# A change to a kernel

A Trainium2 kernel in raw Bass. Each change is traced through the code before it is run; then its result is given, and at the end why.

## The inputs

The reference program's inputs, by name, type and shape:

~~~text
L0_attn_x: float32 [8, 512, 128]
L0_attn_ln0_g: float32 [128]
L0_attn_ln0_b: float32 [128]
L0_attn_ln1_g: float32 [128]
L0_attn_ln1_b: float32 [128]
L0_attn_time_decay: float32 [128]
L0_attn_time_first: float32 [128]
L0_attn_tm_k: float32 [128]
L0_attn_tm_v: float32 [128]
L0_attn_tm_r: float32 [128]
L0_attn_Wk: float32 [128, 128]
L0_attn_Wv: float32 [128, 128]
L0_attn_Wr: float32 [128, 128]
L0_attn_Wo: float32 [128, 128]
L0_attn_cm_k: float32 [128]
L0_attn_cm_r: float32 [128]
L0_attn_Wck: float32 [128, 512]
L0_attn_Wcv: float32 [512, 128]
L0_attn_Wcr: float32 [128, 128]
L0_ffn_ln1_g: float32 [128]
L0_ffn_ln1_b: float32 [128]
L0_ffn_ln2_g: float32 [128]
L0_ffn_ln2_b: float32 [128]
L0_ffn_Wq: float32 [128, 128]
L0_ffn_Wk: float32 [128, 128]
L0_ffn_Wv: float32 [128, 128]
L0_ffn_Wo: float32 [128, 128]
L0_ffn_Wg: float32 [128, 8]
L0_ffn_W1: float32 [8, 128, 512]
L0_ffn_b1: float32 [8, 512]
L0_ffn_W2: float32 [8, 512, 128]
L0_ffn_b2: float32 [8, 128]
~~~

## The kernel

This version passes the check below. Parts that the changes do not touch are left out, as marked.

~~~python
from contextlib import ExitStack
import concourse.bass as bass
from concourse import mybir
F32 = mybir.dt.float32
F32R = mybir.dt.float32r
U32 = mybir.dt.uint32
ALU = mybir.AluOpType
ACT = mybir.ActivationFunctionType
AX_X = mybir.AxisListType.X
P = 128
EPS = 1e-5
VEC = ["L0_attn_ln0_g", "L0_attn_ln0_b", "L0_attn_ln1_g", "L0_attn_ln1_b", "L0_attn_time_decay",
# ... lines 13 to 18 left out
        self.sem, self.per, self.start = handle, per, start
    def at(self, b, k):
        return b * self.per + (k + self.start)
    def due(self, b, k):
        return not isinstance(b, int) or self.at(b, k) > self.start
class Chain:
    def __init__(self, engine, handle, per):
        self.engine, self.sem, self.per = engine, handle, per
    def begin(self, b, k=0):
        self.b, self.k = b, k
    def step(self, instruction):
        self.k += 1
        instruction.then_inc(self.sem, 1)
    def wait(self):
        self.engine.wait_ge(self.sem, self.b * self.per + self.k)
    def link(self, instruction):
        self.step(instruction)
        self.wait()
    def end(self):
        assert self.k == self.per, (self.sem, self.k, self.per)
def build(nc, t, out):
    x = t["L0_attn_x"]
    B, T, C = x.shape
# ... lines 42 to 54 left out
    with ExitStack() as ctx:
# ... lines 56 to 88 left out
        D = sb("D", [P, T])
# ... lines 90 to 93 left out
        V = sb("V", [P, T])
        R = sb("R", [P, T])
        PP = sb("PP", [P, T + 1])
        EE = sb("EE", [P, 4, T])
        EV = sb("EV", [P, T])
        AA = sb("AA", [P, T + 1])
        BB = sb("BB", [P, T + 1])
        N2 = K
        D1 = D
        DD = EV
        N1 = EV
        GT = MV
        Y1 = sb("Y1", [P, NT, C])
        KK = EE
# ... lines 108 to 170 left out
        USES = ["kt2", "qt2", "kt3", "qt3", "q2_1", "wo", "xc", "kk0", "kk1", "q2_2", "kk2", "kk3", "rr", "kv", "zh", "k",
                "kt0", "q2_3", "q", "ZA", "qt0", "K", "V", "R", "kt1", "qt1", "q2_0", "v"]
# ... lines 173 to 197 left out
        exps_ready = sig("exps_ready")
        r_ready = sig("r_ready")
        n2_ready = sig("n2_ready")
        bb_ready = sig("bb_ready")
        d1_ready = sig("d1_ready")
# ... lines 203 to 239 left out
        dve_h, dve_a, dve_c = sem("dve_h"), sem("dve_a"), sem("dve_c")
# ... lines 241 to 248 left out
        def apart(engine):
# ... lines 250 to 252 left out
            if engine is nc.gpsimd:
                engine.tensor_tensor(unread, half[:, 0:1], half[:, 0:1], ALU.mult)
# ... lines 255 to 258 left out
        def roles(tail, head, core, post, first=FIRST):
# ... lines 260 to 272 left out
        def extras(s, *parts):
            for b, table in parts:
                if b is not None:
                    for step in table.get(s, ()):
                        step(b)
# ... lines 278 to 312 left out
        def _(pool):
# ... lines 314 to 322 left out
            pool.memset(AA[:, 0:1], 0.0).then_inc(s_const, 1)
            pool.memset(BB[:, 0:1], 0.0).then_inc(s_const, 1)
# ... lines 325 to 331 left out
            own_a = Chain(pool, pool_a, 8)
            own_c = Chain(pool, pool_c, 1)
            def rstd(own, mv, rs, both):
                var = mv[:, :, 1]
                own.link(pool.tensor_scalar(rs[:, 1, :], var, EPS, None, ALU.add))
# ... lines 337 to 339 left out
                own.link(last)
                own.link(pool.tensor_tensor(rs[:, 1, :], rs[:, 0, :], rs[:, 0, :], ALU.mult))
                own.step(pool.tensor_tensor(rs[:, 1, :], rs[:, 1, :], var, ALU.mult))
                own.wait()
                apart(pool)
                own.link(pool.tensor_scalar(rs[:, 1, :], rs[:, 1, :], EPS, None, ALU.add))
                own.link(pool.tensor_tensor(rs[:, 2, :], rs[:, 1, :], half[:, :], ALU.pow))
                return pool.tensor_tensor(rs[:, 3, :], rs[:, 2, :], rs[:, 0, :], ALU.mult)
# ... lines 348 to 350 left out
            def head_norm(b):
                own_h.begin(b)
# ... lines 353 to 356 left out
            def head_shift(b):
                shift(b, "ZA").then_inc(hd_ready.sem, 1)
            def head_sigmoid(b):
                pool.wait_ge(a_taken, use(b, "R") + 1)
                apart(pool)
                pool.tensor_scalar(R[:, :], R[:, :], 0.5, 0.5, ALU.mult, ALU.add).then_inc(r_ready.sem, 1)
            def side(b):
                pool.wait_ge(exps_ready.sem, exps_ready.at(b, 1))
                pool.tensor_tensor(N2[:, :], EE[:, 3, :], V[:, :], ALU.mult).then_inc(n2_ready.sem, 1)
            def wkv_out(b):
                own_a.begin(b)
                pool.wait_ge(bb_ready.sem, bb_ready.at(b, 1))
                own_a.link(pool.tensor_tensor(D1[:, :], EE[:, 2, :], BB[:, 0:T], ALU.mult))
                pool.tensor_tensor(D1[:, :], D1[:, :], EE[:, 3, :], ALU.add).then_inc(d1_ready.sem, 1)
            def residual(b):
                pool.wait_ge(za_ready.sem, za_ready.at(b, 1))
                pool.tensor_tensor(Y1[:, :, :], Y1[:, :, :], X[:, :, :], ALU.add).then_inc(y1x_ready.sem, 1)
            def sigmoid(b):
                pool.wait_ge(a_taken, use(b, "rr") + 1)
                apart(pool)
                pool.tensor_scalar(RT[:, :, :], RT[:, :, :], 0.5, 0.5, ALU.mult, ALU.add).then_inc(rt_ready.sem, 1)
            def norm_1(b):
                own_a.begin(b, 1)
                pool.wait_ge(a_stats.sem, a_stats.at(b, 1))
                apart(pool)
                rstd(own_a, mvA, rsA, False).then_inc(a_rstd.sem, 1)
            def tail_shift(b):
                shift(b, "xc").then_inc(d_ready.sem, 1)
            def square(b):
                for f in range(NF):
                    pool.wait_ge(a_taken, use(b, f"kk{f}") + 1)
                    pool.tensor_tensor(KK[:, f, :], KK[:, f, :], KK[:, f, :], ALU.mult).then_inc(kk_ready.sem, 1)
            def norm_2(b):
                own_a.begin(b, 2)
                pool.wait_ge(a_stats.sem, a_stats.at(b, 2))
                apart(pool)
                rstd(own_a, mvA, rsA, True).then_inc(a_rstd.sem, 1)
                own_a.end()
            def residual_2(b):
                pool.wait_ge(a_rstd.sem, a_rstd.at(b, 2))
                apart(pool)
                for c in range(NT):
                    last = pool.tensor_scalar(Z1[:, c, :], X1[:, c, :], mvA[:, c, 0:1], rsA[:, 0, c:c + 1],
                                              ALU.subtract, ALU.mult)
                last.then_inc(z1_ready.sem, 1)
            def keep(b):
                pool.wait_ge(z1_ready.sem, z1_ready.at(b, 1))
                if y_taken.due(b - 1, 1):
                    pool.wait_ge(y_taken.sem, y_taken.at(b - 1, 1))
                pool.tensor_tensor(XZ[:, :, :], X1[:, :, :], Z1[:, :, :], ALU.add)
                pool.tensor_scalar(Z1b[:, :, :], Z1[:, :, :], 1.0, None, ALU.mult).then_inc(kept.sem, 1)
            def c_norm(b):
                own_c.begin(b)
                pool.wait_ge(c_stats.sem, c_stats.at(b, 1))
                apart(pool)
                rstd(own_c, mvC, rsC, False).then_inc(c_rstd.sem, 1)
                own_c.end()
            def c_split(b):
# ... lines 415 to 421 stand in the diff
            def turn(*elements):
                for s, tail, head, core, post, past in roles(*elements):
                    for at in (s, s + 0.5):
                        extras(at, (post, POST), (core, CORE), (tail, TAIL), (head, HEAD))
            over(pool, turn)
        @block.scalar
        def _(act):
            act.wait_ge(s_colT, 1)
            act.activation(cols[:, :], psA[:, 0:NV + E * NF], ACT.Copy).then_inc(s_cols, 1)
            act.wait_ge(s_cols, 1)
            act.activation(wdec[:, :], col["L0_attn_time_decay"], ACT.Exp).then_inc(s_dec, 1)
            act.wait_ge(s_const, N_CONST)
            act.activation(idle_act[:, :], half[:, 0:1], ACT.Copy).then_inc(h_taken.sem, 1)
            def affine(dst, src, g, c):
                return act.activation(dst, src, ACT.Identity, bias=col[c], scale=col[g])
            def head_rows(b):
                act.wait_ge(a_full, use(b, "ZA") + 1)
                affine(XA[:, 1:T + 1], psA[:, :], "L0_attn_ln0_g", "L0_attn_ln0_b").then_inc(a_taken, 1)
            def head_k(b):
                act.wait_ge(a_full, use(b, "K") + 1)
                act.activation(K[:, :], psA[:, :], ACT.Copy).then_inc(a_taken, 1)
            def head_v(b):
                act.wait_ge(a_full, use(b, "V") + 1)
                act.activation(V[:, :], psA[:, :], ACT.Copy).then_inc(a_taken, 1)
            def head_r(b):
                act.wait_ge(a_full, use(b, "R") + 1)
                act.activation(R[:, :], psA[:, :], ACT.Tanh, scale=0.5).then_inc(a_taken, 1)
            def wkv_exps(b):
                act.wait_ge(args_ready.sem, args_ready.at(b, 1))
                act.activation(EE[:, :, :], EE[:, :, :], ACT.Exp).then_inc(exps_ready.sem, 1)
            def rows_1(b):
                act.wait_ge(a_full, use(b, "xc") + 1)
                affine(XA[:, 1:T + 1], psA[:, :], "L0_attn_ln1_g", "L0_attn_ln1_b").then_inc(a_taken, 1)
            def relu(f):
                def step(b):
                    act.wait_ge(a_full, use(b, f"kk{f}") + 1)
                    act.activation(KK[:, f, :], psA[:, :], ACT.Relu).then_inc(a_taken, 1)
                return step
            def receptance(b):
                act.wait_ge(a_full, use(b, "rr") + 1)
                act.activation(RT[:, :, :], tokens(psA[:, :]), ACT.Tanh, scale=0.5).then_inc(a_taken, 1)
            def rows_2(b):
                act.wait_ge(a_full, use(b, "zh") + 1)
                affine(HT[:, :], psA[:, :], "L0_ffn_ln1_g", "L0_ffn_ln1_b").then_inc(a_taken, 1)
            def split_k(b):
                act.wait_ge(a_full, use(b, "k") + 1)
                act.activation(KA[:, :, :, 0:DH].bitcast(F32R), heads(psA[:, :]), ACT.Copy).then_inc(hi_ready.sem, 1)
                act.wait_ge(hi_ready.sem, hi_ready.at(b, 1))
                act.activation(KA[:, :, :, 2 * DH:RS], KA[:, :, :, 0:DH], ACT.Copy).then_inc(hi_copied.sem, 1)
            def split_q(b):
                act.wait_ge(a_full, use(b, "q") + 1)
                act.activation(QA[:, :, :, 0:DH].bitcast(F32R), heads(psA[:, :]), ACT.Copy).then_inc(hi_ready.sem, 1)
                act.wait_ge(hi_ready.sem, hi_ready.at(b, 2))
                act.activation(QA[:, :, :, DH:2 * DH], QA[:, :, :, 0:DH], ACT.Copy).then_inc(hi_copied.sem, 1)
            def take_kt(g):
                def step(b):
                    act.wait_ge(a_full, use(b, f"kt{g}") + 1)
                    act.activation(KT[:, g, :], psA[:, :], ACT.Copy).then_inc(a_taken, 1)
                return step
            def take_qt(g):
                def step(b):
                    act.wait_ge(a_full, use(b, f"qt{g}") + 1)
                    act.activation(Q1[:, g, :], psA[:, :], ACT.Copy).then_inc(a_taken, 1)
                return step
            def take_v(b):
                if v_full.due(b, 0):
                    act.wait_ge(v_full.sem, v_full.at(b, 0))
                act.wait_ge(a_full, use(b, "v") + 1)
                act.activation(VA[:, :, :, 0:DH], heads(psA[:, :]), ACT.Copy).then_inc(a_taken, 1)
            def q2(b, g):
                act.wait_ge(a_full, use(b, f"q2_{g}") + 1)
                act.activation(Q2[:, g % 2, :], psA[:, :], ACT.Copy).then_inc(a_taken, 1)
            def exps(b, g, c, j):
                n = g * NT * G + c * G + j
                if j == 0 and v_full.due(b, g * NT + c - 1):
                    act.wait_ge(v_full.sem, v_full.at(b, g * NT + c - 1))
                act.wait_ge(t_full.sem, t_full.at(b, n + 1))
                act.activation(PT[:, (c % 2) * G + j, :], psT[:, n % 2, :], ACT.Exp,
                               scale=SCALE).then_inc(t_taken.sem, 1)
            def c_ctx(b):
                act.wait_ge(x_full.sem, x_full.at(b, X_CTX + 1))
                act.activation(CXT[:, :], psX[:, :], ACT.Copy).then_inc(x_taken.sem, 1)
            def c_norm(b):
                act.wait_ge(x_full.sem, x_full.at(b, X_ROWS + 1))
                affine(MH[:, :], psX[:, :], "L0_ffn_ln2_g", "L0_ffn_ln2_b")
                affine(MT[:, :], psX[:, :], "L0_ffn_ln2_g", "L0_ffn_ln2_b").then_inc(x_taken.sem, 1)
            def c_gate(b):
                act.wait_ge(x_taken.sem, x_taken.at(b, X_LOGITS + 1))
                act.activation(EX[:, :, :], EX[:, :, :], ACT.Exp).then_inc(ex_ready.sem, 1)
            def c_gate_t(b):
                act.wait_ge(x_full.sem, x_full.at(b, X_GATE + 1))
                act.activation(WTT, psX[0:E, :], ACT.Copy).then_inc(x_taken.sem, 1)
            def gelu(b, e, f):
                if f == 0 and y_full.due(b, e - 1):
                    act.wait_ge(y_full.sem, y_full.at(b, e - 1))
                act.wait_ge(h_full.sem, h_full.at(b, e * NF + f + 1))
# ... lines 518 to 524 stand in the diff
            def turn(*elements):
                for s, tail, head, core, post, past in roles(*elements):
                    g, k = divmod(s, PER)
                    for i in range(2):
                        extras(s + i / 2, (post, POST), (core, CORE), (head, HEAD), (tail, TAIL))
                        if k < NT and core is not None:
                            exps(core, g, k, 2 * i)
                            exps(core, g, k, 2 * i + 1)
                        if k >= NT and post is not None:
                            gelu(post, 2 * g + (k - NT) // 2, (k - NT) % 2 * 2 + i)
                        if k == 5 and i == 0:
                            nxt = core if g + 1 < NG else tail
                            if nxt is not None:
                                q2(nxt, (g + 1) % NG)
                    if s == SLOTS - 1 and core is not None:
                        c_ctx(core)
            over(act, turn)
        @block.tensor
        def _(pe):
            pe.wait_ge(s_ident, 2)
            pe.wait_ge(s_vec, N_VEC)
            pe.transpose(psA[:, 0:NV + E * NF], rows[:, :], ident[0:NV + E * NF, 0:NV + E * NF]).then_inc(s_colT, 1)
            pe.wait_ge(s_cols, 1)
            pe.wait_ge(s_const, N_CONST)
            pe.wait_ge(s_sq, N_SQ)
            def transposes(dst, src):
                for c in range(NT):
                    last = pe.transpose(chunk(dst, c), src[:, c, :], ident[:, :])
                return last
            def to_tokens(dst, src, w):
                for c in range(NT):
                    last = pe.matmul(chunk(dst, c), chunk(src, c), w, start=True, stop=True)
                return last
            def head_rows(b):
                pe.wait_ge(zh_ready.sem, zh_ready.at(b, 1))
                if not isinstance(b, int) or b > 0:
                    pe.wait_ge(a_taken, use(b, "ZA"))
                transposes(psA, ZA).then_inc(a_full, 1)
            def head_k(b):
                pe.wait_ge(hmix_ready.sem, hmix_ready.at(b, 1))
                pe.wait_ge(a_taken, use(b, "K"))
                pe.matmul(psA[:, :], sq["L0_attn_Wk"][:, :], MK[:, :], start=True, stop=True).then_inc(a_full, 1)
            def head_v(b):
                pe.wait_ge(hmix_ready.sem, hmix_ready.at(b, 2))
                pe.wait_ge(a_taken, use(b, "V"))
                pe.matmul(psA[:, :], sq["L0_attn_Wv"][:, :], MV[:, :], start=True, stop=True).then_inc(a_full, 1)
            def head_r(b):
                pe.wait_ge(hmix_ready.sem, hmix_ready.at(b, 3))
                pe.wait_ge(a_taken, use(b, "R"))
                pe.matmul(psA[:, :], sq["L0_attn_Wr"][:, :], MR[:, :], start=True, stop=True).then_inc(a_full, 1)
            def time_mix_out(b):
                pe.wait_ge(g_ready.sem, g_ready.at(b, 1))
                pe.wait_ge(a_taken, use(b, "wo"))
                to_tokens(psA, GT, sq["L0_attn_Wo"][:, :]).then_inc(a_full, 1)
            def rows_1(b):
                pe.wait_ge(za_ready.sem, za_ready.at(b, 1))
                pe.wait_ge(a_taken, use(b, "xc"))
                transposes(psA, ZA).then_inc(a_full, 1)
            def channel_mix_in(f):
                def step(b):
                    if f == 0:
                        pe.wait_ge(mix_ready.sem, mix_ready.at(b, 1))
                    pe.wait_ge(a_taken, use(b, f"kk{f}"))
                    pe.matmul(psA[:, :], chunk(wck, f), MK[:, :], start=True, stop=True).then_inc(a_full, 1)
                return step
            def receptance(b):
# ... lines 591 to 599 left out
            def channel_mix(b):
# ... lines 601 to 603 left out
            def rows_2(b):
# ... lines 605 to 617 left out
            def turn_k(g):
                def step(b):
                    pe.wait_ge(hi_copied.sem, hi_copied.at(b, 1))
                    pe.wait_ge(a_taken, use(b, f"kt{g}"))
                    transposes(psA, KA[:, :, g * G:(g + 1) * G, :].rearrange("p c h w -> p c (h w)")).then_inc(a_full, 1)
                return step
            def turn_q(g):
                def step(b):
                    pe.wait_ge(hi_copied.sem, hi_copied.at(b, 2))
                    pe.wait_ge(a_taken, use(b, f"qt{g}"))
                    transposes(psA, QA[:, :, g * G:(g + 1) * G, :].rearrange("p c h w -> p c (h w)")).then_inc(a_full, 1)
                return step
# ... lines 630 to 660 left out
                    r = slice(j * HW, (j + 1) * HW)
                    last = pe.matmul(psV[r, :], VA[:, c, g * G + j, :], PT[:, (c % 2) * G + j, :],
                                     start=(c == 0), stop=(c == NT - 1))
                last.then_inc(v_full.sem, 1)
            def context(b, g):
                pe.wait_ge(ct_ready.sem, ct_ready.at(b, g + 1))
                for c in range(NT):
                    last = pe.transpose(chunk(psV, c), chunk(CT, c), ident[:, :])
                last.then_inc(c_full.sem, 1)
            def c_ctx(b):
                pe.wait_ge(cx_ready.sem, cx_ready.at(b, NG))
                if x_taken.due(b, X_CTX):
                    pe.wait_ge(x_taken.sem, x_taken.at(b, X_CTX))
                transposes(psX, CX[:, :, :, :].rearrange("p c h d -> p c (h d)")).then_inc(x_full.sem, 1)
            def c_out(b):
                pe.wait_ge(x_taken.sem, x_taken.at(b, X_OUT))
                to_tokens(psX, CXT, sq["L0_ffn_Wo"][:, :]).then_inc(x_full.sem, 1)
            def c_norm(b):
                pe.wait_ge(x_taken.sem, x_taken.at(b, X_ROWS))
                pe.wait_ge(zm_ready.sem, zm_ready.at(b, 1))
                transposes(psX, ZM).then_inc(x_full.sem, 1)
            def c_logits(b):
                pe.wait_ge(x_taken.sem, x_taken.at(b, X_LOGITS))
                for c in range(NT):
                    last = pe.matmul(psX[:, c * E:(c + 1) * E], chunk(MT, c), wg[:, :], start=True, stop=True)
                last.then_inc(x_full.sem, 1)
            def c_gate(b):
                pe.wait_ge(wt_ready.sem, wt_ready.at(b, 1))
                pe.wait_ge(x_taken.sem, x_taken.at(b, X_GATE))
                for c in range(NT):
                    last = pe.transpose(chunk(psX[0:E, :], c), WT[:, c, :], ident[:, :])
                last.then_inc(x_full.sem, 1)
            def c_bias(b):
                pe.wait_ge(x_taken.sem, x_taken.at(b, X_BIAS))
                to_tokens(psX, WTT, b2[:, :]).then_inc(x_full.sem, 1)
            def hidden(b, core, e, f):
                n = e * NF + f
                if n == 0:
                    pe.wait_ge(s_w1s, 1)
                if n % (2 * NF) == 0 and core is not None:
                    pe.wait_ge(t_taken.sem, t_taken.at(core, (n // (2 * NF) + 1) * NT * G))
                elif n > 1:
                    pe.wait_ge(h_taken.sem, h_taken.at(b, n - 1))
                w = slice(f * P, (f + 1) * P)
                bank = psT[:, f % 2, :]
                pe.matmul(bank, w1h[:, e, w], MH[:, :], start=True, stop=False)
                pe.matmul(bank, w1l[:, e, w], MH[:, :], start=False, stop=False)
                if n == 0:
                    pe.wait_ge(ml_ready.sem, ml_ready.at(b, 1))
                pe.matmul(bank, w1h[:, e, w], ML[:, :], start=False, stop=True).then_inc(h_full.sem, 1)
            def expert(b, e, c, f):
                if c == 0 and f == 0:
                    pe.wait_ge(s_w2, 16)
                    pe.wait_ge(h_taken.sem, h_taken.at(b, (e + 1) * NF))
                    pe.wait_ge(y_taken.sem, y_taken.at(b, e))
                last = pe.matmul(chunk(psY, c), chunk(H1[:, e % 2, f, :], c), w2[:, e, f, :],
                                 start=(f == 0), stop=(f == NF - 1))
                if c == NT - 1 and f == NF - 1:
# ... lines 719 to 729 stand in the diff
                    nxt = core if g + 1 < NG else tail
                    tiles = score_tiles(k) if nxt is not None else ()
                    now = (post, POST), (core, CORE), (head, HEAD), (tail, TAIL)
                    e, c = expert_chunk(s)
                    experts = past if s < FIRST else post
                    early, late = c == NT - 1, c == 0
                    if early and experts is not None:
                        for f in range(NF):
                            expert(experts, e, c, f)
                    extras(s, *now)
                    if k < NT:
                        for j in range(G):
                            if core is not None:
                                score_t(core, post, g, k, j)
                            if j >= G - len(tiles):
                                score(nxt, (g + 1) % NG, tiles[j - G + len(tiles)])
                            if not early and not late and experts is not None:
                                expert(experts, e, c, j)
                            if k and j == 1 and core is not None:
                                times_v(core, g, k - 1)
                            if j == 1:
                                extras(s + 0.5, *now)
                    else:
                        for u in tiles[:len(tiles) // 2]:
                            score(nxt, (g + 1) % NG, u)
                        if k == NT and core is not None:
                            times_v(core, g, NT - 1)
                        if k == 5 and nxt is not None:
                            q2(nxt, (g + 1) % NG)
                        if post is not None:
                            hidden(post, core, 2 * g + (k - NT) // 2, (k - NT) % 2 * 2)
                        if not early and not late and experts is not None:
                            for f in range(NF):
                                expert(experts, e, c, f)
                        for u in tiles[len(tiles) // 2:]:
                            score(nxt, (g + 1) % NG, u)
                        extras(s + 0.5, *now)
                        if post is not None:
                            hidden(post, core, 2 * g + (k - NT) // 2, (k - NT) % 2 * 2 + 1)
                        if k == 5 and core is not None:
                            context(core, g)
                    if late and experts is not None:
                        for f in range(NF):
                            expert(experts, e, c, f)
                    if s == SLOTS - 1 and core is not None:
                        c_ctx(core)
            over(pe, turn)
        @block.vector
        def _(dve):
            own_h = Chain(dve, dve_h, 3)
            own_a = Chain(dve, dve_a, 8)
            own_m = Chain(dve, dve_m, NG)
            own_x = Chain(dve, dve_x, NG)
            own_c = Chain(dve, dve_c, 13)
            dve.wait_ge(s_dec, 1)
            dve.tensor_scalar(wdec[:, :], wdec[:, :], -1.0, None, ALU.mult).then_inc(s_wrow, 1)
            dve.memset(wrow[:, :], 0.0).then_inc(s_wrow, 1)
            dve.wait_ge(s_wrow, 2)
            dve.tensor_scalar(wrow[:, :], wrow[:, :], wdec[:, 0:1], None, ALU.add).then_inc(s_wrow, 1)
            dve.wait_ge(s_wrow, 3)
            dve.wait_ge(s_const, N_CONST)
            dve.tensor_copy(idle_dve[:, :], half[:, 0:1]).then_inc(y_taken.sem, 1)
            def split_w1():
                dve.wait_ge(s_w1, 16)
                dve.tensor_copy(w1h[:, :, :], w1).then_inc(s_wrow, 1)
                dve.wait_ge(s_wrow, 4)
                dve.tensor_tensor(w1l[:, :, :], w1, w1h[:, :, :].bitcast(F32), ALU.subtract).then_inc(s_w1s, 1)
            def stats(own, src, st, mv):
                for c in range(NT):
                    last = dve.bn_stats(st[:, c, :], src[:, c, :])
                own.step(last)
                own.wait()
                apart(dve)
                for c in range(NT):
                    last = dve.bn_aggr(mv[:, c, :], st[:, c, :])
                return last
            def normed(dst, src, mv, rs):
                for c in range(NT):
                    last = dve.tensor_scalar(dst[:, c, :], src[:, c, :], mv[:, c, 0:1], rs[:, c:c + 1],
                                             ALU.subtract, ALU.mult)
                return last
            def mix(dst, name):
                return dve.scalar_tensor_tensor(out=dst[:, :], in0=D[:, :], scalar=col[name], in1=XA[:, 0:T],
                                                op0=ALU.mult, op1=ALU.add)
            def head_stats(b):
                own_h.begin(b)
                dve.wait_ge(x_in.sem, x_in.at(b, 16))
                stats(own_h, X, stH, mvH).then_inc(h_stats.sem, 1)
            def head_norm(b):
                dve.wait_ge(h_rstd.sem, h_rstd.at(b, 1))
                normed(ZA, X, mvH, rsH[:, 3, :]).then_inc(zh_ready.sem, 1)
                normed(Z0, X, mvH, rsH[:, 0, :])
            def head_mixes(b):
                dve.wait_ge(hd_ready.sem, hd_ready.at(b, 1))
                for m, n in ((MK, "L0_attn_tm_k"), (MV, "L0_attn_tm_v"), (MR, "L0_attn_tm_r")):
                    mix(m, n).then_inc(hmix_ready.sem, 1)
            def wkv_args(b):
                dve.wait_ge(a_taken, use(b, "K") + 1)
                own_h.link(dve.tensor_tensor_scan(PP[:, 1:T + 1], wrow[:, :], K[:, :], NEG, ALU.add, ALU.max))
                dve.scalar_tensor_tensor(out=EE[:, 0, :], in0=PP[:, 0:T], scalar=wdec[:, 0:1], in1=PP[:, 1:T + 1],
                                         op0=ALU.add, op1=ALU.subtract)
                dve.tensor_tensor(EE[:, 1, :], K[:, :], PP[:, 1:T + 1], ALU.subtract)
                own_h.link(dve.scalar_tensor_tensor(out=DD[:, :], in0=K[:, :], scalar=col["L0_attn_time_first"],
                                                    in1=PP[:, 0:T], op0=ALU.add, op1=ALU.subtract))
# ... lines 834 to 855 stand in the diff
                dve.wait_ge(a_full, use(b, "wo") + 1)
                dve.tensor_tensor(Y1[:, :, :], tokens(psA[:, :]), Z0[:, :, :], ALU.add).then_inc(a_taken, 1)
                dve.wait_ge(a_taken, use(b, "wo") + 1)
                stats(own_a, Y1, stA, mvA).then_inc(a_stats.sem, 1)
            def norm_1(b):
                dve.wait_ge(a_rstd.sem, a_rstd.at(b, 1))
                normed(ZA, Y1, mvA, rsA[:, 0, :]).then_inc(za_ready.sem, 1)
            def mixes(b):
                dve.wait_ge(d_ready.sem, d_ready.at(b, 1))
                for m, n in ((MK, "L0_attn_cm_k"), (MR, "L0_attn_cm_r")):
                    mix(m, n).then_inc(mix_ready.sem, 1)
            def stats_2(b):
                own_a.begin(b, 7)
                dve.wait_ge(rt_ready.sem, rt_ready.at(b, 1))
                dve.wait_ge(a_full, use(b, "kv") + 1)
                dve.tensor_tensor(RT[:, :, :], tokens(psA[:, :]), RT[:, :, :], ALU.mult).then_inc(a_taken, 1)
                dve.wait_ge(y1x_ready.sem, y1x_ready.at(b, 1))
                dve.wait_ge(a_taken, use(b, "kv") + 1)
                if kept.due(b, 0):
                    dve.wait_ge(kept.sem, kept.at(b, 0))
                dve.tensor_tensor(X1[:, :, :], RT[:, :, :], Y1[:, :, :], ALU.add).then_inc(x_used.sem, 1)
                dve.wait_ge(x_used.sem, x_used.at(b, 1))
                stats(own_a, X1, stA, mvA).then_inc(a_stats.sem, 1)
                own_a.end()
            def norm_2(b):
                dve.wait_ge(a_rstd.sem, a_rstd.at(b, 2))
                normed(ZA, X1, mvA, rsA[:, 3, :]).then_inc(za_ready.sem, 1)
            def split_k(b):
                dve.wait_ge(hi_ready.sem, hi_ready.at(b, 1))
                dve.tensor_tensor(KA[:, :, :, DH:2 * DH], heads(psA[:, :]), KA[:, :, :, 0:DH],
                                  ALU.subtract).then_inc(a_taken, 1)
            def split_q(b):
                dve.wait_ge(hi_ready.sem, hi_ready.at(b, 2))
                dve.tensor_tensor(QA[:, :, :, 2 * DH:RS], heads(psA[:, :]), QA[:, :, :, 0:DH],
                                  ALU.subtract).then_inc(a_taken, 1)
            def maximum(b, g, u):
                c, j = divmod(u, G)
                n = g * NT * G + u
                dve.wait_ge(s_full.sem, s_full.at(b, n + 1))
                dve.tensor_reduce(NM[:, c, g * G + j:g * G + j + 1], psS[:, n % 2, :], AX_X, ALU.max,
                                  negate=True).then_inc(s_taken.sem, 1)
            def maxima_beside_q(b, g):
                own_m.begin(b, g)
                dve.wait_ge(s_taken.sem, s_taken.at(b, (g + 1) * NT * G))
                hs = slice(g * G, (g + 1) * G)
                own_m.link(dve.tensor_copy(QA[:, :, hs, RS].bitcast(F32R), NM[:, :, hs]))
                dve.tensor_tensor(QA[:, :, hs, RS + 1], NM[:, :, hs], QA[:, :, hs, RS],
                                  ALU.subtract).then_inc(m_ready.sem, 1)
            def context_t(b, g):
                dve.wait_ge(v_full.sem, v_full.at(b, (g + 1) * NT))
                dve.tensor_copy(CT[:, :], psV[:, :]).then_inc(ct_ready.sem, 1)
            def context(b, g):
                dve.wait_ge(c_full.sem, c_full.at(b, g + 1))
                if g == 0:
                    own_x.begin(b)
                    if x_full.due(b - 1, X_CTX + 1):
                        dve.wait_ge(x_full.sem, x_full.at(b - 1, X_CTX + 1))
                ctx4 = psV[:, :].rearrange("p (c j w) -> p c j w", c=NT, w=HW)
                own_x.link(dve.reciprocal(RD[:, :, :], ctx4[:, :, :, DH]))
                dve.tensor_tensor(CX[:, :, g * G:(g + 1) * G, :], ctx4[:, :, :, 0:DH],
                                  RD[:, :, :].unsqueeze(3).to_broadcast([P, NT, G, DH]), ALU.mult).then_inc(cx_ready.sem, 1)
                if g == NG - 1:
                    own_x.end()
            def c_ctx(b):
                own_c.begin(b)
                dve.wait_ge(kept.sem, kept.at(b, 1))
                dve.wait_ge(x_full.sem, x_full.at(b, X_OUT + 1))
                dve.tensor_tensor(XZ[:, :, :], tokens(psX[:, :]), XZ[:, :, :], ALU.add)
                dve.tensor_tensor(Y3[:, :, :], tokens(psX[:, :]), Z1b[:, :, :], ALU.add).then_inc(x_taken.sem, 1)
                dve.wait_ge(x_taken.sem, x_taken.at(b, X_OUT + 1))
                stats(own_c, Y3, stC, mvC).then_inc(c_stats.sem, 1)
            def c_norm(b):
                dve.wait_ge(c_rstd.sem, c_rstd.at(b, 1))
                normed(ZM, Y3, mvC, rsC[:, 0, :]).then_inc(zm_ready.sem, 1)
            def bc(v):
                return v.unsqueeze(2).to_broadcast([P, NT, E])
            def c_gate(b):
                own_c.begin(b, 1)
                dve.wait_ge(x_full.sem, x_full.at(b, X_LOGITS + 1))
                logits = psX[:, 0:NT * E].rearrange("p (c e) -> p c e", e=E)
                own_c.link(dve.tensor_reduce(g1[:, :], logits, AX_X, ALU.max))
                dve.tensor_tensor(EX[:, :, :], logits, bc(g1[:, :]), ALU.subtract).then_inc(x_taken.sem, 1)
            def c_top(b):
                own_c.begin(b, 2)
                dve.wait_ge(ex_ready.sem, ex_ready.at(b, 1))
                own_c.link(dve.tensor_reduce(g1[:, :], EX[:, :, :], AX_X, ALU.add))
                own_c.link(dve.reciprocal(g2[:, :], g1[:, :]))
                own_c.step(dve.tensor_tensor(PR[:, :, :], EX[:, :, :], bc(g2[:, :]), ALU.mult))
                own_c.wait()
                apart(dve)
                for c in range(NT):
                    last = dve.max(M8[:, c, :], PR[:, c, :])
                own_c.step(last)
                own_c.wait()
                apart(dve)
                for c in range(NT):
                    last = dve.max_index(I8[:, c, :], M8[:, c, :], PR[:, c, :])
                own_c.link(last)
                own_c.link(dve.tensor_copy(IF[:, :, :], I8[:, :, 0:2]))
                experts = iota[:, :].unsqueeze(1).to_broadcast([P, NT, E])
                dve.tensor_tensor(K0[:, :, :], experts, bc(IF[:, :, 0]), ALU.is_equal)
                own_c.link(dve.tensor_tensor(K1[:, :, :], experts, bc(IF[:, :, 1]), ALU.is_equal))
                own_c.link(dve.tensor_tensor(K0[:, :, :], K0[:, :, :], K1[:, :, :], ALU.add))
                own_c.link(dve.tensor_tensor(K1[:, :, :], PR[:, :, :], K0[:, :, :], ALU.mult))
                own_c.link(dve.tensor_reduce(g1[:, :], K1[:, :, :], AX_X, ALU.add))
                own_c.link(dve.reciprocal(g2[:, :], g1[:, :]))
                dve.tensor_tensor(WT[:, :, :], K1[:, :, :], bc(g2[:, :]), ALU.mult).then_inc(wt_ready.sem, 1)
                own_c.end()
            def c_bias(b):
                dve.wait_ge(x_full.sem, x_full.at(b, X_BIAS + 1))
                dve.wait_ge(y_taken.sem, y_taken.at(b, 2))
                dve.tensor_tensor(RES[:, :, :], tokens(psX[:, :]), RES[:, :, :], ALU.add).then_inc(x_taken.sem, 1)
            def add_expert(b, e):
                dve.wait_ge(y_full.sem, y_full.at(b, e + 1))
                if e == 0:
                    dve.wait_ge(wt_ready.sem, wt_ready.at(b, 1))
                    dve.wait_ge(out_done.sem, out_done.at(b, 0))
                elif e == 2:
                    dve.wait_ge(x_taken.sem, x_taken.at(b, X_BIAS + 1))
                else:
                    dve.wait_ge(y_taken.sem, y_taken.at(b, e))
                before = XZ if e == 0 else RES
                for c in range(NT):
# ... lines 979 to 986 stand in the diff
                for s, tail, head, core, post, past in roles(*elements):
                    g, k = divmod(s, PER)
                    nxt = core if g + 1 < NG else tail
                    tiles = score_tiles(k) if nxt is not None else ()
                    now = (post, POST), (tail, TAIL), (head, HEAD)
                    e, c = expert_chunk(s)
                    experts = past if s < FIRST else post
                    if k == 5 and core is not None:
                        context_t(core, g)
                    extras(s, *now)
                    for u in tiles[:len(tiles) // 2]:
                        maximum(nxt, (g + 1) % NG, u)
                    if k < NT:
                        extras(s + 0.5, *now)
                    for u in tiles[len(tiles) // 2:]:
                        maximum(nxt, (g + 1) % NG, u)
                    if k == NT and nxt is not None:
                        maxima_beside_q(nxt, (g + 1) % NG)
                    if k == 6 and core is not None:
                        context(core, g)
                    if k >= NT:
                        extras(s + 0.5, *now)
                    if c == NT - 1 and experts is not None:
                        add_expert(experts, e)
                if elements[0] is None and elements[1] is not None:
                    split_w1()
            over(dve, turn)
_INS = VEC + SQUARE + ["L0_attn_x", "L0_attn_Wck", "L0_attn_Wcv", "L0_ffn_Wg", "L0_ffn_W1", "L0_ffn_b1",
                       "L0_ffn_W2", "L0_ffn_b2"]
def kernel(**inputs):
    import numpy as _np
    import concourse.bacc as _bacc
    from concourse import mybir as _mybir
    from concourse.bass_utils import run_bass_kernel_spmd as _run
    nc = _bacc.Bacc("TRN2", target_bir_lowering=False, num_devices=1)
    arrays, args = {}, {}
    for name in _INS:
        a = _np.ascontiguousarray(inputs[name])
        arrays[f"in_{name}_dram"] = a
        args[name] = nc.dram_tensor(f"in_{name}_dram", a.shape, _mybir.dt.from_np(a.dtype), kind="ExternalInput").ap()
    shape = inputs["L0_attn_x"].shape
    out = nc.dram_tensor("out_0_dram", shape, _mybir.dt.float32, kind="ExternalOutput").ap()
    build(nc, args, out)
    r = _run(nc, [arrays], core_ids=[0])
    return r.results[0]["out_0_dram"]
~~~

## The check

Each version is built for the chip and then run in the instruction-level simulator with its race detector on. The run must end, and the outputs must be finite and agree with the reference within bounds. A version can fail by a data race, a semaphore race, a deadlock, NaN or inf, wrong values, a read of memory that it has not written, or a refusal by the build. The simulator fills memory that was never written with NaN and refuses most reads of bytes that still belong to an earlier tile.

## Change 1, to the kernel above

~~~diff
--- before.py
+++ after.py
@@ -415,7 +415,7 @@
                 pool.wait_ge(x_taken.sem, x_taken.at(b, X_ROWS + 1))
                 pool.tensor_tensor(ML[:, :], MT[:, :], MH[:, :].bitcast(F32), ALU.subtract).then_inc(ml_ready.sem, 1)
             HEAD = {21: (head_norm,), 24.5: (head_shift,), 27.5: (head_sigmoid,)}
-            TAIL = {4: (side,), 5: (wkv_out,), 9: (norm_1,), 10.5: (tail_shift,), 11.5: (residual,), 13: (square,), 15.5: (sigmoid,), 17: (norm_2,),
+            TAIL = {1: (side,), 3.5: (wkv_out,), 9: (norm_1,), 10.5: (tail_shift,), 11.5: (residual,), 13: (square,), 15.5: (sigmoid,), 17: (norm_2,),
                     18: (residual_2,)}
             CORE = {12: (keep,)}
             POST = {0: (c_norm,), 3: (c_split,)}
@@ -518,7 +518,7 @@
                 act.activation(H1[:, e % 2, f, :], psT[:, f % 2, :], ACT.Gelu_apprx_tanh,
                                bias=cols[:, NV + e * NF + f:NV + e * NF + f + 1]).then_inc(h_taken.sem, 1)
             HEAD = {23.5: (head_rows,), 26: (head_k,), 26.5: (head_v,), 27: (head_r,)}
-            TAIL = {0: (wkv_exps,), 10: (rows_1,), 12: (relu(0),), 12.5: (relu(1),), 13.5: (relu(2),), 14: (relu(3),), 14.5: (receptance,),
+            TAIL = {0: (wkv_exps,), 10: (rows_1,), 12: (relu(0),), 12.5: (relu(1),), 14: (relu(2),), 14.5: (relu(3),), 15: (receptance,),
                     19: (rows_2,), 20: (split_k,), 21: (take_kt(0),), 22: (split_q,), 24.5: (take_qt(0),), 28: (take_kt(1),), 28.5: (take_qt(1),), 30.5: (take_v,)}
             CORE = {0.5: (take_kt(2),), 1: (take_qt(2),), 2: (take_kt(3),), 3: (take_qt(3),)}
             POST = {2: (c_norm,), 4: (c_gate,), 13: (c_gate_t,)}
@@ -719,11 +719,11 @@
                     last.then_inc(y_full.sem, 1)
             HEAD = {23.5: (head_rows,), 26: (head_k,), 26.5: (head_v,), 27: (head_r,)}
             TAIL = {8: (time_mix_out,), 10: (rows_1,), 12: (channel_mix_in(0),), 12.5: (channel_mix_in(1),),
-                    13.5: (channel_mix_in(2),), 14: (channel_mix_in(3),), 14.5: (receptance,), 15.5: (channel_mix,), 18.5: (rows_2,),
+                    14: (channel_mix_in(2),), 14.5: (channel_mix_in(3),), 15: (receptance,), 15.5: (channel_mix,), 19: (rows_2,),
                     20: (project_k,), 21: (turn_k(0),), 22: (project_q,), 24: (turn_q(0),), 28: (turn_k(1),), 28.5: (turn_q(1),),
                     30.5: (project_v,)}
             CORE = {0.5: (turn_k(2),), 1: (turn_q(2),), 2: (turn_k(3),), 3: (turn_q(3),)}
-            POST = {0: (c_out,), 2: (c_norm,), 3: (c_logits,), 12.5: (c_gate,), 14: (c_bias,)}
+            POST = {0: (c_out,), 2: (c_norm,), 3: (c_logits,), 12.5: (c_gate,), 13.5: (c_bias,)}
             def turn(*elements):
                 for s, tail, head, core, post, past in roles(*elements):
                     g, k = divmod(s, PER)
@@ -834,22 +834,27 @@
                 dve.tensor_scalar(EE[:, 2, :], DD[:, :], 0.0, -1.0, ALU.max, ALU.mult)
                 dve.tensor_scalar(EE[:, 3, :], DD[:, :], 0.0, None, ALU.min).then_inc(args_ready.sem, 1)
                 own_h.end()
-            def wkv_scans(b):
+            def wkv_bb(b):
+                dve.wait_ge(exps_ready.sem, exps_ready.at(b, 1))
+                dve.tensor_tensor_scan(BB[:, 1:T + 1], EE[:, 0, :], EE[:, 1, :], 0.0, ALU.mult, ALU.add).then_inc(bb_ready.sem, 1)
+            def wkv_ev(b):
                 own_a.begin(b)
-                dve.wait_ge(exps_ready.sem, exps_ready.at(b, 1))
                 dve.wait_ge(a_taken, use(b, "V") + 1)
-                dve.tensor_tensor_scan(BB[:, 1:T + 1], EE[:, 0, :], EE[:, 1, :], 0.0, ALU.mult, ALU.add).then_inc(bb_ready.sem, 1)
-                own_a.link(dve.tensor_tensor(EV[:, :], EE[:, 1, :], V[:, :], ALU.mult))
-                own_a.link(dve.tensor_tensor_scan(AA[:, 1:T + 1], EE[:, 0, :], EV[:, :], 0.0, ALU.mult, ALU.add))
+                own_a.step(dve.tensor_tensor(EV[:, :], EE[:, 1, :], V[:, :], ALU.mult))
+            def wkv_aa(b):
+                own_a.begin(b, 1)
+                own_a.wait()
+                own_a.step(dve.tensor_tensor_scan(AA[:, 1:T + 1], EE[:, 0, :], EV[:, :], 0.0, ALU.mult, ALU.add))
             def wkv_out(b):
                 own_a.begin(b, 2)
-                own_a.link(dve.tensor_tensor(N1[:, :], EE[:, 2, :], AA[:, 0:T], ALU.mult))
+                own_a.wait()
+                own_a.step(dve.tensor_tensor(N1[:, :], EE[:, 2, :], AA[:, 0:T], ALU.mult))
+                dve.wait_ge(d1_ready.sem, d1_ready.at(b, 1))
+                own_a.link(dve.reciprocal(D1[:, :], D1[:, :]))
                 dve.wait_ge(n2_ready.sem, n2_ready.at(b, 1))
                 own_a.link(dve.tensor_tensor(N1[:, :], N1[:, :], N2[:, :], ALU.add))
                 dve.wait_ge(r_ready.sem, r_ready.at(b, 1))
                 own_a.link(dve.tensor_tensor(N1[:, :], N1[:, :], R[:, :], ALU.mult))
-                dve.wait_ge(d1_ready.sem, d1_ready.at(b, 1))
-                own_a.link(dve.reciprocal(D1[:, :], D1[:, :]))
                 dve.tensor_tensor(GT[:, :], N1[:, :], D1[:, :], ALU.mult).then_inc(g_ready.sem, 1)
             def stats_1(b):
                 own_a.begin(b, 6)
@@ -979,8 +984,8 @@
                     last = dve.scalar_tensor_tensor(out=RES[:, c, :], in0=chunk(psY, c), scalar=WT[:, c, e:e + 1],
                                                     in1=before[:, c, :], op0=ALU.mult, op1=ALU.add)
                 last.then_inc(y_taken.sem, 1)
-            HEAD = {21: (head_stats,), 23: (head_norm,), 25: (head_mixes,), 28.5: (wkv_args,)}
-            TAIL = {5: (wkv_scans,), 6: (wkv_out,), 8.5: (stats_1,), 9.5: (norm_1,), 11.5: (mixes,), 16: (stats_2,), 18: (norm_2,),
+            HEAD = {21: (head_stats,), 23: (head_norm,), 25: (head_mixes,), 29: (wkv_args,)}
+            TAIL = {2: (wkv_bb,), 2.5: (wkv_ev,), 3.5: (wkv_aa,), 5: (wkv_out,), 8.5: (stats_1,), 9.5: (norm_1,), 11.5: (mixes,), 16: (stats_2,), 18: (norm_2,),
                     20.5: (split_k,), 22: (split_q,)}
             POST = {0: (c_ctx,), 1.5: (c_norm,), 3: (c_gate,), 6.5: (c_top,), 14.5: (c_bias,)}
             def turn(*elements):
~~~

### Trace

1. Diff, in order.
 - Pool TAIL: `side` moves from 4 to 1 and `wkv_out` from 5 to 3.5 (N2=K, D1=D, `n2_ready`, `d1_ready`).
 - ACT TAIL: `relu(2)`, `relu(3)` and `receptance` each move half a slot later, to 14, 14.5 and 15 (psA, KK=EE, RT, `a_taken`).
 - PE TAIL: the matching psA writers move to 14, 14.5 and 15, and `rows_2` moves from 18.5 to 19. PE POST: `c_bias` moves from 14 to 13.5 (psX, `x_full`).
 - DVE bodies: `wkv_scans` splits into `wkv_bb`, `wkv_ev` and `wkv_aa`. In `wkv_out` the reciprocal moves ahead of the N2 add (BB, EV=N1, AA, D1, `dve_a`).
 - DVE tables: `wkv_args` moves from 28.5 to 29. The pieces sit at 2, 2.5, 3.5 and 5.

2. Pool `side` at 1. It waits `exps_ready.at(b, 1)` and then writes N2, which is K. Could `wkv_args` still be reading K? Its K reads are the scan, the EE[1] subtract and the linked DD op. All precede the instruction carrying `args_ready` on the vector queue, and the link waits for the DD op to complete. `wkv_exps` waits `args_ready`, so K is free. V is written by `head_v` at 26.5 on ACT, ahead of `wkv_exps` on that queue. The Trainium skill gives ScalarE as a strict FIFO, and the increment sits on the later activation. The guard is the same wait, which does not depend on the slot.

3. Pool `wkv_out` at 3.5. D1 is D. The last readers of D are `head_mixes` at 25, ahead of `wkv_args` on DVE, and the previous tail's `mixes`, earlier still. `bb_ready` is raised by `wkv_bb`, which follows both on the vector queue and itself waits for exps. The reads of EE[2] and EE[3] come after `exps_ready`, already waited for by `side` on Pool. BB column 0 comes from the memset and columns 1..T from the scan. The link puts the product before the add. This chain is closed by `pool.wait_ge(bb_ready.sem, bb_ready.at(b, 1))`.

4. Could the earlier Pool slots make a cycle? The Pool order is `c_norm`(0), `side`(1), `c_split`(3), `wkv_out`(3.5).
 - `side` needs ACT slot 0, which needs DVE `wkv_args` from slot 29 ahead of it.
 - `c_split` needs ACT `c_norm`(2), which needs PE `c_norm`(2), which needs DVE `c_norm`(1.5), which needs Pool `c_norm`(0).
 - `wkv_out` needs DVE slot 2.
 - DVE blocks on D1 only at 5.
 Every edge goes to an earlier slot, so no cycle appears.

5. DVE chain counts, with `dve_a` base 8b. `wkv_ev` steps to 1. `wkv_aa` begins at 1, waits 8b+1 and steps to 2. `wkv_out` begins at 2, waits 8b+2, steps N1 to 3 and links the reciprocal to 4. The N2 add is 5 and the R multiply is 6. `stats_1` begins at 6 and makes 7; `stats_2` begins at 7 and makes 8, so `end` holds with per = 8. For b=0 the waits are 1, 2, 4, 5, 6, 7, 8; for b=1 they are 9, 10, 12, 13, 14, 15, 16. Increments come from DVE alone.

6. N1 is stepped without its own wait. Does the add read it too early? The wait on 8b+4 needs four increments from this element, and N1 holds the third. The value 4 cannot be reached without it, so N1 has landed. The reciprocal is inside the same count, and the final GT multiply follows the wait on 6. Both operands of GT are complete.

7. Removed or moved waits. `wkv_bb` drops the V wait but reads only EE[0] and EE[1]. `wkv_ev` drops the exps wait, yet `wkv_bb` made it earlier on the same queue, and `wkv_ev` keeps `a_taken` for V. EV is also DD: the last readers of DD are EE[2] and EE[3], and the second carries `args_ready`, upstream of exps. N1 overwrites EV after the wait on 2, when the AA scan is done. The previous element's N1 readers ended with its GT multiply, which the later `dve_a` wait in its `stats_1` covers. AA column 0 is the memset. GT is MV, whose reader `head_v` on PE is covered by the V wait.

8. `d1_ready` is now waited for before `n2_ready` and `r_ready`. Pool raises n2 at 1, d1 at 3.5, and R ahead of both, at 27.5. None needs DVE's slot 5, so the wait order cannot block.

9. psA order, against USES. PE gives kk0 at 12, kk1 at 12.5, q2_2 in slot 13 (k=5), kk2 at 14, kk3 at 14.5, rr at 15, kv at 15.5, zh at 19, k at 20. USES reads kk0, kk1, q2_2, kk2, kk3, rr, kv, zh, k. ACT takes q2_2 in slot 13 at i=0, then 14, 14.5, 15; DVE takes kv at 16; ACT takes zh at 19. Both sides match the list.

10. Do PE and ACT block each other there? PE's kk2 waits for q2_2 taken. ACT reaches that after the first gelu of slot 13, whose hidden is issued in PE slot 13. PE's kk3 waits for `relu(2)`, done in ACT `extras(14)`. `rr` waits for `relu(3)`, and `kv` for `receptance` at ACT `extras(15)`. Hidden n needs gelu n-2 only, so slot 14's pairs alternate freely.

11. Pool `square` at 13 now sits until `relu(3)` at 14.5. The next Pool item is `sigmoid` at 15.5, and nothing needed by ACT slots 13 to 15 comes from Pool in between. PE `channel_mix` is partly left out; at 15.5 it still comes after all four relus. DVE `stats_2` at 16 needs `rt_ready`, from Pool 15.5. That closes too.

12. `rows_2` at 19 waits on `norm_2` (DVE 18). ACT `rows_2` at 19 comes before that slot's exps, and PE's extras come before its scores. No reversal.

13. `c_bias` at 13.5 waits `x_taken.at(b, X_BIAS)`, raised by ACT `c_gate_t` at `extras(13)`, which needs PE `c_gate` at 12.5. WTT is therefore written and psX free. ACT reaches slot 13 after gelus whose hiddens are in PE slot 12. DVE still reads at 14.5.

14. `wkv_args` at 29: `context_t` runs first and waits for PE slot 28's `times_v`. K was taken at 26. EE as KK was last read by the tail's `channel_mix` at 15.5, many waits earlier on the DVE path through kv. The first consumer is exps at ACT slot 0.

15. Operands: every moved instruction keeps its engine and memories, and Pool touches only SBUF. Table keys are distinct multiples of 0.5. The bodies of `roles` and `over` and most of `apart` are left out.

16. Weighing: no fault stands. The riskiest new access is the N2 add reading N1 without its own wait; the link on the reciprocal, at count 4, closes it. The forecast is that the version passes, with leftover risk in the unprinted lines.

Verdict before the run: it passes the check (chance of passing: 88 in 100).

### Result

The version passed the check.

## Why change 1 passed

A near version failed with a data race:

~~~text
RaceCondition: Single-core race (core 0)
READ(EV) without proper synchronization with prior op WRITE(EV) which is DVE instruction #34, but this READ is only synchronized with DVE instructions through #33.
Prior Instruction I-5819 : DVE TensorTensor wait:S[dve_a]>=2 out=[dt.float32@EV_set:[[512, 128], [1, 512]]] in=[dt.float32@EE_set+1024:[[2048, 128], [1, 512]], dt.float32@AA_set:[[513, 128], [1, 512]]] op=AluOpType.mult  update:S[dve_a]++1
Current Instruction I-5823 : DVE TensorTensor wait:S[n2_ready]>=1 out=[dt.float32@EV_set:[[512, 128], [1, 512]]] in=[dt.float32@EV_set:[[512, 128], [1, 512]], dt.float32@K_set:[[512, 128], [1, 512]]] op=AluOpType.add  update:S[dve_a]++1
~~~

From that version to this one:

~~~diff
--- before.py
+++ after.py
@@ -851,5 +851,5 @@
                 own_a.step(dve.tensor_tensor(N1[:, :], EE[:, 2, :], AA[:, 0:T], ALU.mult))
                 dve.wait_ge(d1_ready.sem, d1_ready.at(b, 1))
-                own_a.step(dve.reciprocal(D1[:, :], D1[:, :]))
+                own_a.link(dve.reciprocal(D1[:, :], D1[:, :]))
                 dve.wait_ge(n2_ready.sem, n2_ready.at(b, 1))
                 own_a.link(dve.tensor_tensor(N1[:, :], N1[:, :], N2[:, :], ALU.add))
~~~

The place where it could most easily have broken is the new order in `wkv_out`. N1 is EV. The product is now only stepped, `own_a.step(dve.tensor_tensor(N1[:, :], EE[:, 2, :], AA[:, 0:T], ALU.mult))`, so no wait follows it at once. The add of N2 then reads N1.

What holds it is `own_a.link(dve.reciprocal(D1[:, :], D1[:, :]))`. N1 is increment 8b+3 of `dve_a` and the reciprocal 8b+4. The link waits for 8b+4, which the vector engine's own chain cannot reach without N1's increment.

The near version had `own_a.step` there. The add's remaining waits, `d1_ready` and `n2_ready`, are raised by Pool and say nothing about N1. The message names exactly that pair: I-5819, waiting `dve_a` >= 2 and writing EV, is DVE #34, while the add I-5823 is synchronized only through #33.

The deciding rule, from the message, is that a same-engine read on DVE needs a wait or an explicit drain covering the write, whatever the queue order. The Trainium skill's vector engine page agrees that the pipeline flush alone does not make a read-after-write safe. It also reports that one intervening vector op removed the stale read in its measured cases, and the near version had the reciprocal between. Its harm on a chip is unclear and not run.

The trace in hindsight. The forecast was right. Steps 5 and 6 decided it: counts 3 and 4, with the wait at 8b+4 covering N1, match the near version's message.

Step 4, "Every edge goes to an earlier slot", is false: ACT `c_norm` and the PE `c_norm` it waits for are both at slot 2. The order is still acyclic, since PE then depends on DVE slot 1.5.

Step 10, "Hidden n needs gelu n-2 only", is false: with a core present, n = 8 waits on `t_taken` instead, and n = 0 also waits on `s_w1s` and `ml_ready`. Slot 14 issues n = 12 and 13, where the claim holds.

Steps 4, 8 and 11 rest partly on left-out `roles`, `over` or `channel_mix` lines. The pass settles those ordering doubts for the simulator.

To carry over. When a linked instruction becomes a bare step so that other work can run first, find the later wait on the same chain whose count includes it, and check that this wait stands before the first read of its output and before any overwrite of its operands, since waits on another engine's semaphore need not cover it.
